# A change to a kernel

A Trainium2 kernel in Tile for eight cores. Each change is traced through the code before it is run; then its result is given, and at the end why.

## The reference

~~~python
import numpy as np
import jax
import jax.numpy as jnp
def _softmax(x, axis=-1):
    return jax.nn.softmax(x, axis=axis)
def _gelu(x):
    return jax.nn.gelu(x, approximate=True)
def _silu(x):
    return jax.nn.silu(x)
def _sigmoid(x):
    return jax.nn.sigmoid(x)
def _layernorm(x, axis=-1, eps=1e-05):
    m = jnp.mean(x, axis=axis, keepdims=True)
    v = jnp.var(x, axis=axis, keepdims=True)
    return (x - m) / jnp.sqrt(v + eps)
def _scatter_add(tgt, idx, src, axis=0):
    return tgt.at[idx].add(src)
def _segment_sum(src, seg, n):
    return jax.ops.segment_sum(src, seg, n)
kernel_name = 'mk_rec_standalone_d1_rec_r8_3d0e9f'
def setup_float32(seed: int=0):
    np.random.seed(seed)
    _w = jnp.asarray
    def _rec_inputs():
        import jax
        import jax.numpy as jnp
        _rk = jax.random.key(0)
        r_inputs = -0.000520686 + 1.00062 * jax.random.normal(jax.random.fold_in(_rk, 1), (512, 256), jnp.float32)
        return r_inputs
    r_inputs = _rec_inputs()
    def _L0_rec_setup():
        import jax, jax.numpy as jnp
        import numpy as np
        NUM_FIELDS = 32
        EMBED_DIM = 64
        CIN_UNITS = [128, 128, 128]
        BATCH = 1024
        key = jax.random.key(0)
        ks = jax.random.split(key, 9)
        inputs = jax.random.normal(ks[0], (BATCH, NUM_FIELDS * EMBED_DIM), dtype=jnp.float32)
        W1 = jax.random.normal(ks[1], (CIN_UNITS[0], NUM_FIELDS * NUM_FIELDS), dtype=jnp.float32) * 0.02
        b1 = jax.random.normal(ks[2], (CIN_UNITS[0],), dtype=jnp.float32) * 0.02
        W2 = jax.random.normal(ks[3], (CIN_UNITS[1], NUM_FIELDS * CIN_UNITS[0]), dtype=jnp.float32) * 0.02
        b2 = jax.random.normal(ks[4], (CIN_UNITS[1],), dtype=jnp.float32) * 0.02
        W3 = jax.random.normal(ks[5], (CIN_UNITS[2], NUM_FIELDS * CIN_UNITS[1]), dtype=jnp.float32) * 0.02
        b3 = jax.random.normal(ks[6], (CIN_UNITS[2],), dtype=jnp.float32) * 0.02
        fc_W = jax.random.normal(ks[7], (1, sum(CIN_UNITS)), dtype=jnp.float32) * 0.02
        fc_b = jax.random.normal(ks[8], (1,), dtype=jnp.float32) * 0.02
        return {'inputs': inputs, 'W1': W1, 'b1': b1, 'W2': W2, 'b2': b2, 'W3': W3, 'b3': b3, 'fc_W': fc_W, 'fc_b': fc_b}
    _L0_rec_all = _L0_rec_setup()
    _L0_rec_in = {k: v for k, v in _L0_rec_all.items() if k in ('W1', 'b1', 'W2', 'b2', 'W3', 'b3', 'fc_W', 'fc_b')}
    del _L0_rec_all
    return {'r_inputs': r_inputs, 'L0_rec_W1': _L0_rec_in['W1'], 'L0_rec_b1': _L0_rec_in['b1'], 'L0_rec_W2': _L0_rec_in['W2'], 'L0_rec_b2': _L0_rec_in['b2'], 'L0_rec_W3': _L0_rec_in['W3'], 'L0_rec_b3': _L0_rec_in['b3'], 'L0_rec_fc_W': _L0_rec_in['fc_W'], 'L0_rec_fc_b': _L0_rec_in['fc_b']}
def reference_float32(r_inputs, L0_rec_W1, L0_rec_b1, L0_rec_W2, L0_rec_b2, L0_rec_W3, L0_rec_b3, L0_rec_fc_W, L0_rec_fc_b):
    import jax
    import jax.numpy as jnp
    def _L0_rec_ref(inputs, W1, b1, W2, b2, W3, b3, fc_W, fc_b):
        import jax, jax.numpy as jnp
        import numpy as np
        NUM_FIELDS = 32
        EMBED_DIM = 64
        CIN_UNITS = [128, 128, 128]
        BATCH = 1024
        X0 = inputs.reshape(-1, NUM_FIELDS, EMBED_DIM)
        Xi = X0
        pools = []
        for W, b in ((W1, b1), (W2, b2), (W3, b3)):
            out_ch = W.shape[0]
            m = Xi.shape[1]
            Wr = W.reshape(out_ch, NUM_FIELDS, m)
            Xi = jnp.einsum('bhd,bmd,ohm->bod', X0, Xi, Wr) + b[None, :, None]
            pools.append(Xi.sum(axis=-1))
        concat = jnp.concatenate(pools, axis=-1)
        return concat @ fc_W.T + fc_b
    y = _L0_rec_ref(r_inputs, L0_rec_W1, L0_rec_b1, L0_rec_W2, L0_rec_b2, L0_rec_W3, L0_rec_b3, L0_rec_fc_W, L0_rec_fc_b)
    return y
_drawn_inputs = setup_float32
def setup_float32(seed=0):
    import zlib
    import numpy as np
    out = dict(_drawn_inputs(seed))
    spreads = {}
    factors = {}
    for name, (base, spread) in spreads.items():
        noise = np.random.default_rng([zlib.crc32(name.encode()), seed]).standard_normal(out[name].shape)
        drawn = base * np.exp(spread * noise) if base else spread * noise
        out[name] = jnp.asarray(drawn.astype(out[name].dtype))
    for name, factor in factors.items():
        out[name] = (out[name] * factor).astype(out[name].dtype)
    return out
def setup_inputs():
    return {k: jnp.asarray(v).astype(jnp.bfloat16) for k, v in setup_float32(0).items()}
def reference(**inputs):
    out = reference_float32(**{k: v.astype(jnp.float32) for k, v in inputs.items()})
    return jax.tree.map(lambda v: v.astype(jnp.bfloat16), out)
~~~

## The kernel

This version passes the check below.

~~~python
import struct
from concourse import bass, mybir
from concourse.ap import AP
BF = mybir.dt.bfloat16
F32 = mybir.dt.float32
ALU = mybir.AluOpType
ACTF = mybir.ActivationFunctionType
ENG = mybir.EngineType
GROUPS = [list(range(8))]
ONE_PAIR = struct.unpack("f", struct.pack("I", 0x3F803F80))[0]
def input_shard_spec():
    m = ("core_a", "core_b", "hbm")
    return {
        "r_inputs": (m, None),
        "L0_rec_W1": (m, None),
        "L0_rec_b1": (m,),
        "L0_rec_W2": (None, m),
        "L0_rec_W3": (None, m),
    }
def window(view, start, dims):
    return AP(view.tensor, view.offset + start, [list(view.ap[0])] + [list(d) for d in dims])
def kernel(tc, ins, outs):
    nc = tc.nc
    x, w1, w2, w3 = (ins[k] for k in ("r_inputs", "L0_rec_W1", "L0_rec_W2", "L0_rec_W3"))
    fcw, fcb = ins["L0_rec_fc_W"], ins["L0_rec_fc_b"]
    b1, b2, b3 = ins["L0_rec_b1"], ins["L0_rec_b2"], ins["L0_rec_b3"]
    with (
        tc.sbuf_pool(name="sb", bufs=1) as sb,
        tc.psum_pool(name="psA", bufs=5) as psA,
        tc.psum_pool(name="ps", bufs=1) as ps,
        nc.allow_non_contiguous_dma(reason="small vectors"),
        tc.manual_schedule(engines={ENG.PE, ENG.DVE, ENG.Activation, ENG.SP, ENG.Pool}),
    ):
        w3s = sb.tile([128, 4, 128], BF, name="w3s")
        w2s = sb.tile([128, 4, 128], BF, name="w2s")
        w1z = sb.tile([16, 3072], BF, name="w1z")
        XD = sb.tile([128, 512], BF, name="XD")
        X0e = sb.tile([128, 512], BF, name="X0e")
        B = sb.tile([128, 512], BF, name="B")
        ones = sb.tile([128, 128], BF, name="ones")
        idh = sb.tile([128, 2, 32], BF, name="idh")
        idw = sb.tile([128, 2, 128], BF, name="idw")
        P = sb.tile([128, 4, 32, 4], BF, name="P")
        E = sb.tile([128, 5, 32, 4], BF, name="E")
        ws = sb.tile([128, 5, 32, 4], BF, name="ws")
        wd = sb.tile([128, 128], BF, name="wd")
        fc3 = sb.tile([128, 1], BF, name="fc3")
        b2c = sb.tile([128, 1], BF, name="b2c")
        b3c = sb.tile([128, 1], BF, name="b3c")
        LB = sb.tile([128, 129], BF, name="LB")
        dm = sb.tile([128, 512], BF, name="dm")
        x1 = sb.tile([128, 4, 129], F32, name="x1")
        sel = sb.tile([128, 2], F32, name="sel")
        v3m = sb.tile([128, 2, 4], BF, name="v3m")
        v3r = sb.tile([128, 4, 4, 4, 2], BF, name="v3r")
        v3d = sb.tile([128, 4], BF, name="v3d")
        v3t = sb.tile([128, 97], BF, name="v3t")
        zx = sb.tile([128, 65], BF, name="zx")
        w1m = sb.tile([128, 5, 16], BF, name="w1m")
        w1t = sb.tile([128, 8, 5, 16], BF, name="w1t")
        cm = sb.tile([128, 128], BF, name="cm")
        clm = sb.tile([128, 2, 128], BF, name="clm")
        Cf = sb.tile([128, 4, 128], BF, name="Cf")
        Cb = sb.tile([128, 4, 128], BF, name="Cb")
        cs = [sb.tile([128, 2, 128], BF, name=f"cs{k}") for k in range(2)]
        fcbb = sb.tile([2, 1], BF, name="fcbb")
        ym = sb.tile([2, 4], BF, name="ym")
        ya = sb.tile([2, 8, 4], BF, name="ya")
        ysum = sb.tile([128, 4], F32, name="ysum")
        seen = sb.tile([1, 1], F32, name="seen")
        junk = sb.tile([128, 4, 129], BF, name="junk")
        pid = nc.vector.partition_id()
        xv = x.rearrange("(b h4) (hh d) -> (h4 hh) b d", b=8, hh=4)
        nc.gpsimd.dma_start(out=fc3[:], in_=fcw[:, 256:384].rearrange("a p -> p a"))
        nc.sync.dma_start(out=w3s[:].rearrange("p a b -> p (a b)"), in_=w3[:, :])
        nc.sync.dma_start(out=w1z[:].rearrange("m (u k) -> m u k", u=3),
                          in_=w1[:, :].unsqueeze(1).to_broadcast([16, 3, 1024]))
        nc.sync.dma_start(out=X0e[0:32, :].rearrange("p (b d) -> p b d", b=8), in_=xv)
        nc.vector.memset(ones[:].bitcast(F32), ONE_PAIR)
        nc.vector.memset(wd[:], 0.0)
        nc.vector.memset(dm[:, 0:128], 0.0)
        nc.gpsimd.memset(ws[:].rearrange("m t h q -> m (t h q)").bitcast(F32), 0.0)
        nc.gpsimd.affine_select(out=idh[:], in_=ones[:, 0:64].rearrange("p (u j) -> p u j", u=2),
                                pattern=[[0, 2], [-1, 32]], compare_op=ALU.is_equal,
                                fill=0.0, base=0, channel_multiplier=1)
        nc.vector.memset(dm[:, 128:512], 0.0)
        nc.scalar.activation(junk[0:1, 0, 0:1], dm[0:1, 0:1], ACTF.Copy)
        nc.sync.dma_start(out=wd[0:16, 64:65], in_=b1.rearrange("(p a) -> p a", a=1))
        nc.sync.dma_start(out=w2s[:].rearrange("p a b -> p (a b)"), in_=w2[:, :])
        nc.sync.dma_start(out=XD[0:32, :].rearrange("p (b d) -> p b d", b=8), in_=xv)
        nc.sync.dma_start(out=v3t[:, 96:97], in_=fcw[:, 128:256].rearrange("a p -> p a"))
        idf = idh[:].rearrange("p u j -> p (u j)")
        nc.vector.memset(X0e[64:128, :].bitcast(F32), ONE_PAIR)
        nc.vector.tensor_copy(E[:, 4], window(idf, 0, [[1, 32], [0, 4]]))
        nc.vector.tensor_copy(E[:, 0:4], window(idf, 1, [[4, 4], [1, 32], [1, 4]]))
        nc.scalar.activation(X0e[32:64, :].rearrange("p (a b) -> p a b", a=4),
                             ones[32:64].unsqueeze(1).to_broadcast([32, 4, 128]), ACTF.Copy)
        nc.vector.tensor_scalar(E[:, 3, :, 3:4], E[:, 3, :, 3:4], 0.5, None, ALU.mult)
        nc.vector.memset(XD[64:128, :].bitcast(F32), ONE_PAIR)
        nc.sync.dma_start(out=b2c[:], in_=b2.rearrange("(p a) -> p a", a=1))
        nc.sync.dma_start(out=b3c[:], in_=b3.rearrange("(p a) -> p a", a=1))
        x1ps = ps.tile([128, 4, 128], F32, name="x1ps")
        x1all = x1ps[:].rearrange("p a b -> p (a b)")
        misc = ps.tile([128, 320], F32, name="misc")
        cps = ps.tile([128, 512], F32, name="cps")
        def keep_busy(n):
            for _ in range(n):
                nc.tensor.matmul(x1ps[:, 0], dm[:, 0:128], dm[:, 0:128], start=False, stop=False)
        with tc.collective(replica_groups=GROUPS, sems=6,
                           shared_outs=[v3t[:, 0:64], w1t[:], Cf[:], Cb[:], LB[0:64, 0:128], ya[:]]) as cc:
            sv, sw, sc, sd, sl, sy = cc.sems
            wide = idw[:].rearrange("p u j -> p (u j)")
            nc.gpsimd.affine_select(out=idw[:], in_=ones[:].unsqueeze(1).to_broadcast([128, 2, 128]),
                                    pattern=[[0, 2], [-1, 128]], compare_op=ALU.is_equal,
                                    fill=0.0, base=0, channel_multiplier=1)
            XX = [sb.tile([128, 512], BF, name=f"xx{t}") for t in range(4)]
            def pick(k, cols=slice(0, 512)):
                A = psA.tile([128, cols.stop - cols.start], F32, name="A")
                nc.tensor.matmul(A[:], E[:, k].rearrange("p h q -> p (h q)"), X0e[:, cols], start=True, stop=True)
                return A
            for _ in range(2):
                nc.tensor.matmul(x1ps[:, 0], dm[:, 0:128], dm[:, 0:128], start=True, stop=True)
            for k in range(2):
                nc.tensor.matmul(x1all, dm[:, 0:128], dm[:], start=True, stop=k < 1)
            keep_busy(1)
            def rows(r):
                return w1z[:, 32 * r:32 * r + 512].rearrange("m (a b) -> m a b", b=32)[:, :, 0:16]
            nc.gpsimd.tensor_copy(wd[0:16, 32:64], window(w1z[:], 2048, [[33, 32]]))
            nc.vector.tensor_copy(rows(17), rows(48))
            wst = ws[0:16].rearrange("m t h q -> m t q h")
            nc.vector.tensor_add(wst[:, 0:3], window(w1z[:], 1, [[4, 3], [1, 4], [33, 32]]),
                                 window(w1z[:], 1056, [[128, 3], [32, 4], [33, 32]]))
            nc.scalar.activation(wst[:, 4], window(w1z[:], 1440, [[32, 4], [33, 32]]), ACTF.Copy)
            nc.vector.tensor_copy(P[:], window(wide, 7, [[16, 4], [4, 32], [3, 4]]))
            nc.vector.memset(v3t[:, 64:96], 0.0)
            nc.vector.memset(zx[:, 0:64], 0.0)
            nc.vector.memset(LB[64:128, :], 0.0)
            nc.vector.memset(LB[0:64, 128:129], 0.0)
            nc.sync.dma_start(out=LB[64:65, 0:128], in_=fcw[0:1, 0:128])
            nc.sync.dma_start(out=fcbb[:], in_=fcb.rearrange("(p a) -> p a", a=1).to_broadcast([2, 1]))
            for i in range(4):
                nc.tensor.matmul(misc[:, i:i + 1], w3s[:, i, :], fc3[:], start=True, stop=True)
            nc.scalar.activation(v3m[:], misc[:, 0:4].unsqueeze(1).to_broadcast([128, 2, 4]), ACTF.Copy)
            nc.scalar.activation(wst[:, 3], window(w1z[:], 13, [[1, 4], [33, 32]]), ACTF.Copy)
            iv = cc.remote_dma_broadcast_einops(v3t[:, 0:64].rearrange("p (u r f) -> p u r f", u=2, r=8), v3m[:],
                                                remote_sem=sv, repeat="R p u f -> S p u R f")
            cc.wait_inc(sv, iv, acquire=[v3t[:, 0:64]])
            nc.gpsimd.tensor_mul(XD[32:64, :], X0e[0:32, :], X0e[0:32, :])
            lo, hi = slice(0, 256), slice(256, 512)
            keep_busy(1)
            nc.tensor.matmul(x1ps[:, 0, 0:40], dm[:, 0:128], dm[:, 0:40], start=False, stop=False)
            B0, B1 = pick(4, lo), pick(4, hi)
            nc.scalar.activation(B[:, 0:256], B0[:], ACTF.Copy)
            A0 = psA.tile([128, 512], F32, name="A")
            def pick_a0(c):
                nc.tensor.matmul(A0[:, c], E[:, 0].rearrange("p h q -> p (h q)"), X0e[:, c], start=True, stop=True)
            pick_a0(slice(0, 192))
            Wp = psA.tile([128, 5, 16], F32, name="A")
            I16 = idh[:, 0, 0:16]
            wsf = ws[:].rearrange("m t h q -> m t (h q)")
            for t in range(3):
                nc.tensor.matmul(Wp[:, t], wsf[:, t], I16, start=True, stop=True)
            for t in (4, 3):
                nc.tensor.matmul(Wp[:, 3], wsf[:, t], I16, start=t == 4, stop=t == 3)
            nc.tensor.matmul(Wp[:, 4], wd[:], I16, start=True, stop=True)
            nc.scalar.activation(w1m[:], Wp[:], ACTF.Copy)
            pick_a0(slice(192, 512))
            nc.scalar.activation(B[:, 256:512], B1[:], ACTF.Copy)
            nc.scalar.activation(zx[:, 64:65], fc3[:], ACTF.Copy)
            iw = cc.remote_dma_broadcast_einops(w1t[:].rearrange("p r t m -> p r (t m)"),
                                                w1m[:].rearrange("p t m -> p (t m)"),
                                                remote_sem=sw, repeat="R p f -> S p R f")
            cc.wait_inc(sw, iw, acquire=[w1t[:]])
            v = v3t[:, bass.ds(pid * 4 + 1, 34)]
            nc.vector.tensor_copy(v3r[:], window(v, 0, [[1, 4], [1, 4], [4, 4], [15, 2]]))
            nc.vector.tensor_copy(v3d[:], v3t[:, bass.ds(pid * 4, 4)])
            for c in (lo, hi):
                nc.vector.tensor_mul(XX[0][:, c], A0[:, c], B[:, c])
            A1l = cps[:, hi]
            nc.tensor.matmul(A1l, E[:, 1].rearrange("p h q -> p (h q)"), X0e[:, lo], start=True, stop=True)
            for i in range(4):
                nc.tensor.matmul(cps[32 * i:32 * i + 32, 0:128], v3r[:, i].rearrange("p q t w -> p (q t w)"), w2s[:, i, :],
                                 start=True, stop=True, tile_position=(0, 32 * i))
            for i in range(4):
                nc.tensor.matmul(misc[32 * i:32 * i + 32, 192:320], v3d[:, i:i + 1].to_broadcast([128, 32]),
                                 w2s[:, i, :], start=True, stop=True, tile_position=(0, 32 * i))
            for i in range(4):
                nc.tensor.matmul(misc[32 * i:32 * i + 32, 64:192], v3t[:, 96:97].to_broadcast([128, 32]), w2s[:, i, :],
                                 start=True, stop=True, tile_position=(0, 32 * i))
            A1h = psA.tile([128, 2, 128], F32, name="A")
            for k in range(2):
                nc.tensor.matmul(A1h[:, k], E[:, 1].rearrange("p h q -> p (h q)"), X0e[:, 256 + 128 * k:384 + 128 * k],
                                 start=True, stop=True)
            A2l, A2h = pick(2, lo), pick(2, hi)
            A3l, A3h = pick(3, lo), pick(3, hi)
            nc.scalar.activation(cm[:], cps[:, 0:128], ACTF.Copy)
            for sem, X, w in ((sd, Cb, 1), (sc, Cf, 0)):
                ic = cc.remote_dma_broadcast_einops(
                    X[:], cm[w:128:2], remote_sem=sem, repeat="R (p t) m -> S (R p) t m", sizes={"t": 4})
                cc.wait_inc(sem, ic, acquire=[X[:]])
            nc.scalar.activation(clm[:].rearrange("p x m -> p (x m)"), misc[:, 64:320], ACTF.Copy)
            il = cc.remote_dma_broadcast_einops(LB[0:64, 0:128], clm[0:128:32], remote_sem=sl,
                                                repeat="R h x m -> S (x R h) m")
            cc.wait_inc(sl, il, acquire=[LB[0:64, 0:128]])
            a1 = sb.tile([128, 256], BF, name="a1")
            nc.scalar.activation(a1[:], A1h[:].rearrange("p a b -> p (a b)"), ACTF.Copy)
            nc.vector.tensor_mul(XX[1][:, lo], A1l, B[:, lo])
            nc.gpsimd.tensor_mul(XX[1][:, hi], a1[:], B[:, hi])
            a23 = sb.tile([128, 2, 256], BF, name="a23")
            nc.scalar.activation(a23[:, 0], A2h[:], ACTF.Copy)
            nc.scalar.activation(a23[:, 1], A3h[:], ACTF.Copy)
            nc.vector.tensor_mul(XX[2][:, lo], A2l[:], B[:, lo])
            nc.vector.tensor_mul(XX[3][:, lo], A3l[:], B[:, lo])
            for t in (2, 3):
                nc.vector.tensor_mul(XX[t][:, hi], a23[:, t - 2], B[:, hi])
            blk = [slice(128 * k, 128 * k + 128) for k in range(4)]
            def x1_add(t, ks=range(4), last=False):
                for k in ks:
                    nc.tensor.matmul(x1ps[:, k].rearrange("p (r m) -> p r m", r=8), (XX[t] if t < 4 else XD)[:, blk[k]],
                                     w1t[:, :, t], start=False, stop=last and k == 3)
            x1_add(4)
            nc.tensor.matmul(misc[0:65, 8:9], v3t[:, 32:97], b2c[:], start=True, stop=False)
            nc.tensor.matmul(misc[0:65, 8:9], zx[:], b3c[:], start=False, stop=True)
            nc.scalar.activation(LB[0:65, 128:129], misc[0:65, 8:9], ACTF.Copy)
            x1_add(0)
            x1_add(1, range(2))
            x1_add(2, range(1))
            cs012 = psA.tile([128, 3, 128], F32, name="A")
            csp = [cs012[:, t] for t in range(3)] + [cps[:, 0:128]]
            for t in range(4):
                nc.tensor.matmul(csp[t], P[:, t].rearrange("p h q -> p (h q)"), Cb[:, 3 - t], start=True, stop=t < 3)
            x1_add(2, range(1, 2))
            x1_add(3, range(2))
            nc.tensor.matmul(csp[3], idw[:, 0], Cf[:, 3], start=False, stop=True)
            for t in (2, 1):
                x1_add(t, range(2, 4))
            x1_add(3, range(2, 4), last=True)
            nc.vector.tensor_add(cs[0][:], cs012[:, 0:2], Cf[:, 0:2])
            nc.vector.tensor_add(cs[1][:, 0], csp[2], Cf[:, 2])
            nc.scalar.activation(cs[1][:, 1], csp[3], ACTF.Copy)
            for c in (slice(0, 1), slice(1, 4)):
                nc.scalar.activation(x1[:, c, 0:128], x1ps[:, c], ACTF.Copy)
            nc.vector.memset(x1[:, :, 128:129], 1.0)
            nc.vector.memset(sel[:], 0.0)
            nc.vector.memset(sel[0:64, 0:1], 1.0)
            nc.vector.memset(sel[64:128, 1:2], 1.0)
            nc.vector.tensor_copy(seen[:], x1[0:1, 0, 0:1])
            dps = [psA.tile([128, 129], F32, name="A") for _ in range(4)]
            def d_add(k, t, first=False, last=False):
                if t == 4:
                    nc.tensor.matmul(dps[k][:], XD[:, blk[k]], LB[:, 0:129], start=first, stop=last)
                else:
                    nc.tensor.matmul(dps[k][:, 0:128], XX[t][:, blk[k]], cs[t // 2][:, t % 2], start=first, stop=last)
            for k in range(4):
                d_add(k, 4, first=True)
            for k in range(2):
                d_add(k, 0)
            for k in range(4):
                for t in range(k < 2, 4):
                    d_add(k, t, last=t == 3)
                nc.vector.scalar_tensor_tensor(junk[:, k], dps[k][:], 1.0, x1[:, k], ALU.mult, ALU.mult,
                                               accum_out=ysum[:, k:k + 1])
            nc.tensor.matmul(misc[0:2, 32:36], idh[0:2, 0, 0:2], fcbb[:].to_broadcast([2, 4]), start=True, stop=False)
            nc.tensor.matmul(misc[0:2, 32:36], sel[:], ysum[:], start=False, stop=True)
            nc.vector.tensor_copy(ym[:], misc[0:2, 32:36])
            iy = cc.remote_dma_broadcast_einops(ya[:], ym[:], remote_sem=sy, repeat="R p f -> S p R f")
            cc.wait_inc(sy, iy, acquire=[ya[:]])
        nc.sync.dma_start(out=outs[0].rearrange("(r k i) a -> i (r k a)", r=8, k=4),
                          in_=ya[:].rearrange("p r k -> p (r k)"))
~~~

## The check

Each version is built for the chip and then run in the instruction-level simulator with its race detector on. The run must end, and the outputs must be finite and agree with the reference within bounds. A version can fail by a data race, a semaphore race, a deadlock, NaN or inf, wrong values, a read of memory that it has not written, or a refusal by the build. The simulator fills memory that was never written with NaN and refuses most reads of bytes that still belong to an earlier tile. Tile gives a tile its slot at its first write; tiles of one tag take their slots in the order in which the code first writes them, while other ready work may be reordered; a deadlock over slots is found when the kernel is built.

## Change 1, to the kernel above

~~~diff
--- before.py
+++ after.py
@@ -53,13 +53,13 @@
         sel = sb.tile([128, 2], F32, name="sel")
         v3m = sb.tile([128, 2, 4], BF, name="v3m")
         v3r = sb.tile([128, 4, 4, 4, 2], BF, name="v3r")
-        v3d = sb.tile([128, 4], BF, name="v3d")
+        vv = sb.tile([128, 4, 32], BF, name="vv")
         v3t = sb.tile([128, 97], BF, name="v3t")
         zx = sb.tile([128, 65], BF, name="zx")
         w1m = sb.tile([128, 5, 16], BF, name="w1m")
         w1t = sb.tile([128, 8, 5, 16], BF, name="w1t")
         cm = sb.tile([128, 128], BF, name="cm")
-        clm = sb.tile([128, 2, 128], BF, name="clm")
+        clm = sb.tile([128, 128], BF, name="clm")
         Cf = sb.tile([128, 4, 128], BF, name="Cf")
         Cb = sb.tile([128, 4, 128], BF, name="Cb")
         cs = [sb.tile([128, 2, 128], BF, name=f"cs{k}") for k in range(2)]
@@ -87,8 +87,8 @@
         nc.scalar.activation(junk[0:1, 0, 0:1], dm[0:1, 0:1], ACTF.Copy)
         nc.sync.dma_start(out=wd[0:16, 64:65], in_=b1.rearrange("(p a) -> p a", a=1))
         nc.sync.dma_start(out=w2s[:].rearrange("p a b -> p (a b)"), in_=w2[:, :])
+        nc.sync.dma_start(out=v3t[:, 96:97], in_=fcw[:, 128:256].rearrange("a p -> p a"))
         nc.sync.dma_start(out=XD[0:32, :].rearrange("p (b d) -> p b d", b=8), in_=xv)
-        nc.sync.dma_start(out=v3t[:, 96:97], in_=fcw[:, 128:256].rearrange("a p -> p a"))
         idf = idh[:].rearrange("p u j -> p (u j)")
         nc.vector.memset(X0e[64:128, :].bitcast(F32), ONE_PAIR)
         nc.vector.tensor_copy(E[:, 4], window(idf, 0, [[1, 32], [0, 4]]))
@@ -101,7 +101,7 @@
         nc.sync.dma_start(out=b3c[:], in_=b3.rearrange("(p a) -> p a", a=1))
         x1ps = ps.tile([128, 4, 128], F32, name="x1ps")
         x1all = x1ps[:].rearrange("p a b -> p (a b)")
-        misc = ps.tile([128, 320], F32, name="misc")
+        misc = ps.tile([128, 192], F32, name="misc")
         cps = ps.tile([128, 512], F32, name="cps")
         def keep_busy(n):
             for _ in range(n):
@@ -133,7 +133,7 @@
             nc.scalar.activation(wst[:, 4], window(w1z[:], 1440, [[32, 4], [33, 32]]), ACTF.Copy)
             nc.vector.tensor_copy(P[:], window(wide, 7, [[16, 4], [4, 32], [3, 4]]))
             nc.vector.memset(v3t[:, 64:96], 0.0)
-            nc.vector.memset(zx[:, 0:64], 0.0)
+            nc.vector.memset(vv[:].rearrange("p i c -> p (i c)").bitcast(F32), 0.0)
             nc.vector.memset(LB[64:128, :], 0.0)
             nc.vector.memset(LB[0:64, 128:129], 0.0)
             nc.sync.dma_start(out=LB[64:65, 0:128], in_=fcw[0:1, 0:128])
@@ -167,13 +167,15 @@
             pick_a0(slice(192, 512))
             nc.scalar.activation(B[:, 256:512], B1[:], ACTF.Copy)
             nc.scalar.activation(zx[:, 64:65], fc3[:], ACTF.Copy)
+            nc.scalar.activation(zx[:, 0:64], dm[:, 0:64], ACTF.Copy)
             iw = cc.remote_dma_broadcast_einops(w1t[:].rearrange("p r t m -> p r (t m)"),
                                                 w1m[:].rearrange("p t m -> p (t m)"),
                                                 remote_sem=sw, repeat="R p f -> S p R f")
             cc.wait_inc(sw, iw, acquire=[w1t[:]])
             v = v3t[:, bass.ds(pid * 4 + 1, 34)]
             nc.vector.tensor_copy(v3r[:], window(v, 0, [[1, 4], [1, 4], [4, 4], [15, 2]]))
-            nc.vector.tensor_copy(v3d[:], v3t[:, bass.ds(pid * 4, 4)])
+            nc.vector.tensor_copy(vv[:, :, 0], v3t[:, bass.ds(pid * 4, 4)])
+            nc.vector.tensor_copy(vv[:, :, 16], v3t[:, 96:97].to_broadcast([128, 4]))
             for c in (lo, hi):
                 nc.vector.tensor_mul(XX[0][:, c], A0[:, c], B[:, c])
             A1l = cps[:, hi]
@@ -182,25 +184,25 @@
                 nc.tensor.matmul(cps[32 * i:32 * i + 32, 0:128], v3r[:, i].rearrange("p q t w -> p (q t w)"), w2s[:, i, :],
                                  start=True, stop=True, tile_position=(0, 32 * i))
             for i in range(4):
-                nc.tensor.matmul(misc[32 * i:32 * i + 32, 192:320], v3d[:, i:i + 1].to_broadcast([128, 32]),
-                                 w2s[:, i, :], start=True, stop=True, tile_position=(0, 32 * i))
-            for i in range(4):
-                nc.tensor.matmul(misc[32 * i:32 * i + 32, 64:192], v3t[:, 96:97].to_broadcast([128, 32]), w2s[:, i, :],
+                nc.tensor.matmul(misc[32 * i:32 * i + 32, 64:192], vv[:, i], w2s[:, i, :],
                                  start=True, stop=True, tile_position=(0, 32 * i))
             A1h = psA.tile([128, 2, 128], F32, name="A")
             for k in range(2):
                 nc.tensor.matmul(A1h[:, k], E[:, 1].rearrange("p h q -> p (h q)"), X0e[:, 256 + 128 * k:384 + 128 * k],
                                  start=True, stop=True)
-            A2l, A2h = pick(2, lo), pick(2, hi)
+            A2l = psA.tile([128, 256], F32, name="A")
+            for c in (slice(0, 64), slice(64, 256)):
+                nc.tensor.matmul(A2l[:, c], E[:, 2].rearrange("p h q -> p (h q)"), X0e[:, c], start=True, stop=True)
+            A2h = pick(2, hi)
             A3l, A3h = pick(3, lo), pick(3, hi)
             nc.scalar.activation(cm[:], cps[:, 0:128], ACTF.Copy)
             for sem, X, w in ((sd, Cb, 1), (sc, Cf, 0)):
                 ic = cc.remote_dma_broadcast_einops(
                     X[:], cm[w:128:2], remote_sem=sem, repeat="R (p t) m -> S (R p) t m", sizes={"t": 4})
                 cc.wait_inc(sem, ic, acquire=[X[:]])
-            nc.scalar.activation(clm[:].rearrange("p x m -> p (x m)"), misc[:, 64:320], ACTF.Copy)
-            il = cc.remote_dma_broadcast_einops(LB[0:64, 0:128], clm[0:128:32], remote_sem=sl,
-                                                repeat="R h x m -> S (x R h) m")
+            nc.scalar.activation(clm[:], misc[:, 64:192], ACTF.Copy)
+            il = cc.remote_dma_broadcast_einops(LB[0:64, 0:128], clm[0:128:16], remote_sem=sl,
+                                                repeat="R (h x) m -> S (x R h) m", sizes={"x": 2})
             cc.wait_inc(sl, il, acquire=[LB[0:64, 0:128]])
             a1 = sb.tile([128, 256], BF, name="a1")
             nc.scalar.activation(a1[:], A1h[:].rearrange("p a b -> p (a b)"), ACTF.Copy)
~~~

### Trace

1. The hunks, in the diff's order.
 - `v3d` [128,4] gives way to `vv` [128,4,32] BF. `clm` shrinks from [128,2,128] to [128,128].
 - The DMA into `v3t[:, 96:97]` moves ahead of the one into `XD[0:32]`, on the same SP queue.
 - `misc` shrinks from 320 to 192 F32 columns.
 - A DVE memset of `vv` replaces the memset of `zx[:, 0:64]`. An ACT copy from `dm` now fills `zx[:, 0:64]`.
 - Two DVE copies fill `vv[:, :, 0]` and `vv[:, :, 16]`.
 - Eight matmuls become four, into `misc[32i:32i+32, 64:192]`.
 - `A2l` is written in two pieces, columns 0:64 and 64:256, on tag "A".
 - `clm` is copied from 128 columns, and the broadcast on `sl` reads `clm[0:128:16]` with `(h x)` in place of `h x`.

2. `vv` initialisation. The memset runs over `vv[:].rearrange("p i c -> p (i c)").bitcast(F32)`: 128 BF elements are 64 words, with zero bits either way. DVE then writes columns 0 and 16 of each i. The matmul reads all 32 columns of `vv[:, i]`, so is any byte unwritten? Two columns come from the copies and thirty from the memset, and Tile tracks both producers. All 128 partitions are covered.

3. Sources of the two copies. `v3t[:, bass.ds(pid * 4, 4)]` is the same read that fed `v3d`, after `cc.wait_inc(sv, iv, acquire=[v3t[:, 0:64]])`. `v3t[:, 96:97].to_broadcast([128, 4])` reads the column that the moved DMA writes, and a tile dependency covers it at its old and its new place on the SP queue, both traced ahead of the copy. Both operands are SBUF BF with a zero or unit step, and the destination steps 32 elements inside a partition. These are ordinary DVE operands.

4. `zx`. `zx[:, 64:65]` comes from `fc3` and `zx[:, 0:64]` from `dm[:, 0:64]`, which `nc.vector.memset(dm[:, 0:128], 0.0)` filled. The reader is `nc.tensor.matmul(misc[0:65, 8:9], zx[:], b3c[:], ...)`, traced later. All 65 columns are written, with the same values as before.

5. `misc` extents. The remaining uses are columns 0:4, 8:9, 32:36 and 64:192, and the highest end is 192, equal to the new width. 768 bytes fit one 2 KiB bank. Does a start flag on 64:192 spoil an open group? Columns 0:4 are finished, and 8:9 opens with its own `start=True` afterwards. No group is interrupted.

6. `A2l`. The tag order is still A1h, A2l, A2h, A3l, A3h, so the five slots are taken in the same sequence. Both pieces use `start=True` on disjoint columns. The second clears only written-bits of the bank, not data, as the Trainium skill's PSUM page states, and nothing accumulates on piece 0:64. The multiply reads all 256 columns after both.

7. What the four matmuls put where. The Trainium skill's TensorE page gives `lhsT.T @ rhs`, so output row 32i+c is column c of `vv[:, i]` against `w2s[:, i, :]`. For i=0, row 0 holds the diagonal vector `v3d_0` times W2, and row 16 holds fc2 times W2. For i=1 they are rows 32 and 48, and for i=3 rows 96 and 112. All rows other than 32i and 32i+16 are zero.

8. What the broadcast takes. `clm[0:128:16]` selects rows 0, 16, 32, 48, 64, 80, 96, 112, eight rows. With `repeat="R (h x) m -> S (x R h) m", sizes={"x": 2}`, h is outer and x inner:
 - position 0 (row 0) is h=0, x=0: the diagonal product;
 - position 1 (row 16) is h=0, x=1: the fc2 product;
 - position 2 (row 32) is h=1, x=0: diagonal;
 - position 7 (row 112) is h=3, x=1: fc2.
 On the destination `(x R h)`, x=0 goes to `LB` rows 0:32 and x=1 to rows 32:64. So `LB[0:32]` holds the diagonal product and `LB[32:64]` the fc2 product. The size is 2·8·4 = 64 rows, which fits.

9. What it was before. The old copy put `misc[:, 64:320]` into `clm` as `(x m)`: x=0 was columns 64:192, written from `v3t[:, 96:97]` (fc2), and x=1 was columns 192:320, written from `v3d`. The old destination was also `(x R h)`. Hence `LB[0:32]` was fc2 and `LB[32:64]` the diagonal. The new order is the opposite. Does any other line compensate?

10. The consumer is `nc.tensor.matmul(dps[k][:], XD[:, blk[k]], LB[:, 0:129], ...)`. `XD[0:32]` is still loaded from `xv` (x), and `nc.gpsimd.tensor_mul(XD[32:64, :], X0e[0:32, :], X0e[0:32, :])` still makes x². In the reference the fc2 path weights x_h·x1_m by fc2·W2, linear in x, so it belongs on rows 0:32. The third layer's diagonal weights x_h², so it belongs on rows 32:64. `LB` column 128 agrees with this: its rows 0:32 come from `v3t[:, 32:64]` against `b2c`, a linear term. No changed line swaps `XD` or the copies into `vv`. The suspicion stands: fc2·W2 multiplies x², and the diagonal multiplies x.

11. Size of the error. With weights of spread 0.02, fc2·W2 is about 0.02·0.02·√128 ≈ 0.0045 per entry, and x1 about 0.64. Summed over 32·128 products and 64 positions, that path contributes about 0.0045·64·0.64·8 ≈ 1.5, against an output of a few units. Replacing it with an x² sum of similar size is an error of order one, far past bf16 rounding.

12. Remaining places. The `sl` wait and acquire keep the same 64 rows. `clm` is fully written by one ACT copy before its rows are sent. The source split `(h x)` resembles the `(p t)` split of `cm`, though the order of h and x differs between the two sides; how the builder lowers this is not printed.

13. Weighing: no race, unwritten read or slot cycle was found, and the tile sizes fit. The exchanged halves of `LB` are certain on every schedule and give finite numbers. The forecast is finite but wrong outputs.

Verdict before the run: it gives wrong values (chance of passing: 4 in 100).

### Result

The version gave wrong values.

~~~text
AssertionError: relative error 1.490221e+00 > 2e-2
assert 1.4902207776845198 < 0.02
~~~

## Trying a fix

Steps 8 to 10 found it: `LB[0:32]` gets the diagonal product and `LB[32:64]` the fc2 product, against x and x² in `XD`. The relative error 1.490221e+00 over 2e-2 is what that exchange gives. Fc2 must stand in column 0 of `vv`, the diagonal in column 16.

~~~diff
--- before.py
+++ after.py
@@ -175,6 +175,6 @@
             v = v3t[:, bass.ds(pid * 4 + 1, 34)]
             nc.vector.tensor_copy(v3r[:], window(v, 0, [[1, 4], [1, 4], [4, 4], [15, 2]]))
-            nc.vector.tensor_copy(vv[:, :, 0], v3t[:, bass.ds(pid * 4, 4)])
-            nc.vector.tensor_copy(vv[:, :, 16], v3t[:, 96:97].to_broadcast([128, 4]))
+            nc.vector.tensor_copy(vv[:, :, 16], v3t[:, bass.ds(pid * 4, 4)])
+            nc.vector.tensor_copy(vv[:, :, 0], v3t[:, 96:97].to_broadcast([128, 4]))
             for c in (lo, hi):
                 nc.vector.tensor_mul(XX[0][:, c], A0[:, c], B[:, c])
~~~

Rows 0, 32, 64 and 96 of `clm` now hold fc2·W2 and land in `LB[0:32]` beside x. Rows 16, 48, 80 and 112 hold the diagonal and land in `LB[32:64]` beside x². Tile sizes, waits, engines and instruction order stay as they were. The run already ended without a race report, so the remaining risk is a second value fault hidden by the first, and the trace shows none. Chance of passing: 95 in 100.

The patched version passed the check.

The run confirms that exchanging the two destination columns cures the fault, with nothing added to the order; the patched version was not run on a chip. It gives up no part of the change: four matmuls still do the work of eight, and `misc` and `clm` keep their smaller sizes. No second value fault showed. No run tested the other hunks alone.

## Why change 1 failed

A matmul computes `lhsT.T @ rhs` (the Trainium skill's TensorE page), so a column of `vv[:, i]` fixes the output row, and the strided slice with `(h x)` fixes x from that row. Destination `(x R h)` then picks the half of `LB`, which has to agree with the half of `XD` that multiplies it.

Before the change, the column ranges of `misc` protected these lines: the fc2 product stood in 64:192 and the diagonal in 192:320, so `(x m)` gave fc2 x=0 without regard to the order in which the matmuls were written.

A chip executes the same program with the same operands, so its outputs would be wrong too (not run).

The trace in hindsight. Steps 8 to 10 decided it, and they hold; the patched version, which changes only the two destination columns, bears them out. Step 12 left open how the builder lowers `(h x)`; the patched version keeps that string and passes, which settles it for the simulator. Step 11's sizes, the output of "a few units" among them, are estimates.

To carry over. When two broadcast products are merged into one stationary tile, follow each source column through matmul row, strided slice and einops order to its destination rows, and compare those with the unchanged operand that multiplies them.
